# A change to a kernel

A Trainium2 kernel in Tile for eight cores. Each change is traced through the code before it is run; then its result is given, and at the end why.

## The kernel

This version passes the check below. Parts that the changes do not touch are left out, as marked.

~~~python
import numpy as np
from contextlib import ExitStack
import concourse.bass as bass
from concourse import mybir
from concourse.masks import make_identity
AF = mybir.ActivationFunctionType
ALU = mybir.AluOpType
BF16 = mybir.dt.bfloat16
F16 = mybir.dt.float16
F32 = mybir.dt.float32
F32R = mybir.dt.float32r
GROUPS = [list(range(8))]
NB = 396
NI = 3168
NT = 25
def input_shard_spec():
    c = ("core_a", "core_b", "hbm")
    return {
        "L0_attn_a_wq": (None, c, None),
        "L0_attn_a_wk": (None, c, None),
        "L0_attn_a_wv": (None, c, None),
        "L0_ffn_w1": (c, None, None),
# ... lines 23 to 28 left out
def _expert_selector():
    sel = np.zeros((17, NI), np.float32)
    for r in range(8):
        sel[2 * r, NB * r:NB * r + 176] = 1.0
        sel[2 * r + 1, NB * r + 176:NB * r + 352] = 1.0
        sel[16, NB * r + 352:NB * r + NB] = 1.0
    return sel
def _block_selector():
    sel = np.zeros((16, 1024), np.float32)
    for i in range(8):
        sel[i, 128 * i:128 * i + 128] = 1.0
        sel[8 + i, 128 * i:128 * i + 128] = 1.0
    return sel
class Kernel:
    def __init__(self, tc, ins, outs, es):
        self.tc, self.nc, self.ins, self.outs = tc, tc.nc, ins, outs
        self.sb = es.enter_context(tc.sbuf_pool(name="sb", bufs=1))
    def tile(self, shape, dtype, name):
        return self.sb.tile(shape, dtype, name=name)
    def atile(self, shape, dtype, name):
        return self.sa.tile(shape, dtype, name=name)
    def exchange(self, out, src, **pattern):
        with self.tc.collective(replica_groups=GROUPS, shared_outs=[out], sems=1) as cc:
            (recv,) = cc.sems
            inc = cc.remote_dma_broadcast_einops(out, src, remote_sem=recv, **pattern)
            cc.wait_inc(recv, inc, acquire=[out])
    def constants(self):
        nc = self.nc
        self.idb = self.tile([128, 128], BF16, "idb")
        make_identity(nc, self.idb[:])
        self.cmean = self.atile([128, 1], BF16, "cmean")
        nc.vector.memset(self.cmean[:], 1.0 / 256)
        self.cneg = self.atile([128, 1], BF16, "cneg")
        nc.vector.memset(self.cneg[:], -1.0)
        self.shift = self.tile([128, 1], F32, "shift")
        nc.vector.memset(self.shift[:], -32.0)
        self.onesb = self.tile([128, 128], BF16, "onesb")
        nc.vector.memset(self.onesb[:], 1.0)
        self.onesr = self.atile([128, 128], F32R, "onesr")
        nc.vector.tensor_copy(self.onesr[:], self.onesb[:])
        self.warm = self.tile([128, 1], F32, "warm")
        nc.scalar.activation(out=self.warm[:], in_=self.shift[:], func=AF.Exp)
    def late_constants(self):
        nc = self.nc
        self.idf = self.tile([128, 128], F32, "idf")
        nc.gpsimd.tensor_copy(self.idf[:], self.idb[:])
        self.idh = self.tile([128, 128], F16, "idh")
        nc.gpsimd.tensor_copy(self.idh[:], self.idb[:])
        self.iota = self.tile([128, 16], F32, "iota")
        nc.gpsimd.iota(self.iota[:], pattern=[[1, 16]], base=0, channel_multiplier=0,
                       allow_small_or_imprecise_dtypes=True)
    def load(self):
        nc, ins = self.nc, self.ins
        self.x = self.atile([128, 8, 256], BF16, "x")
        xr = ins["L0_attn_a_x"][0].rearrange("(t p) e -> p t e", p=128)
        for n, eng in enumerate((nc.sync, nc.scalar, nc.sync, nc.scalar)):
            eng.dma_start(out=self.x[:, 2 * n:2 * n + 2, :], in_=xr[:, 2 * n:2 * n + 2, :])
        self.wqkv = self.atile([128, 2, 3, 256], BF16, "wqkv")
        for n, (key, eng) in enumerate((("wq", nc.sync), ("wk", nc.scalar), ("wv", nc.sync))):
            eng.dma_start(out=self.wqkv[:, :, n, :],
                          in_=ins["L0_attn_a_" + key].rearrange("(k p) h d -> p k (h d)", p=128))
        self.qks = self.atile([128, 2], BF16, "qks")
        nc.gpsimd.dma_start(out=self.qks[:, 0:1], in_=ins["L0_attn_a_q_scale"][:].unsqueeze(1))
        nc.gpsimd.dma_start(out=self.qks[:, 1:2], in_=ins["L0_attn_a_k_scale"][:].unsqueeze(1))
        blocks = nc.inline_tensor(_block_selector(), name="block_selector")
        self.bsel = self.atile([16, 1024], BF16, "bsel")
        nc.gpsimd.dma_start(out=self.bsel[:], in_=blocks[:, :])
        self.wn = []
        for n, (key, skey) in enumerate((("w1", "sw1"), ("w3", "sw3"))):
            t = self.atile([99, 4, 256], BF16, f"wn{n}")
            w = ins["L0_ffn_" + key].rearrange("e i d -> (e i) d")
            nc.sync.dma_start(out=t[:, 0:3, :], in_=w[0:297, :].rearrange("(t p) d -> p t d", p=99))
            nc.sync.dma_start(out=t[0:55, 3, :], in_=w[297:352, :])
            nc.sync.dma_start(out=t[55:99, 3, :], in_=ins["L0_ffn_" + skey][:, :])
            self.wn.append(t)
        self.w2n = self.atile([32, 8, NB], BF16, "w2n")
        for e in range(2):
            nc.sync.dma_start(out=self.w2n[:, :, 176 * e:176 * e + 176],
                              in_=ins["L0_ffn_w2"].rearrange("(r e) d i -> e d r i", e=2)[e])
        nc.sync.dma_start(out=self.w2n[:, :, 352:NB], in_=ins["L0_ffn_sw2"].rearrange("d (r i) -> d r i", r=8))
        self.gn = self.atile([16, 256], BF16, "gn")
        nc.sync.dma_start(out=self.gn[:], in_=ins["L0_ffn_gate_w"][:, :])
        pid = nc.sync.partition_id()
        self.xown = self.tile([128, 256], BF16, "xown")
        nc.sync.dma_start(out=self.xown[:], in_=ins["L0_attn_a_x"][0][bass.ds(pid * 128, 128), :])
        self.wb = self.tile([128, 2, 3, 32], BF16, "wb")
        self.brow = self.tile([1, 3, 32], BF16, "brow")
        wa, ba = ins["L0_attn_b_w_attn"], ins["L0_attn_b_b_attn"]
        for n in range(3):
            nc.sync.dma_start(out=self.wb[:, :, n, :],
                              in_=wa[:, bass.ds(pid * 32 + 256 * n, 32)].rearrange("(k p) c -> p k c", p=128))
            nc.sync.dma_start(out=self.brow[:, n, :], in_=ba[bass.ds(pid * 32 + 256 * n, 32)].unsqueeze(0))
        self.wo = self.tile([128, 16, 256], BF16, "wo")
        nc.sync.dma_start(out=self.wo[:], in_=ins["L0_attn_a_wo"].rearrange("h d e -> d h e"))
        table = nc.inline_tensor(_expert_selector(), name="expert_selector")
        self.sel = self.tile([17, NI], F16, "sel")
        nc.gpsimd.dma_start(out=self.sel[:], in_=table[:, :])
        self.wproj = self.tile([128, 2, 256], BF16, "wproj")
        nc.sync.dma_start(out=self.wproj[:], in_=ins["L0_attn_b_w_proj"].rearrange("(k p) e -> p k e", p=128))
        self.bproj = self.tile([128, 256], BF16, "bproj")
        nc.sync.dma_start(out=self.bproj[:], in_=ins["L0_attn_b_b_proj"][:].unsqueeze(0).to_broadcast([128, 256]))
    def rsqrt(self, v, y, tag):
        nc = self.nc
        t = self.tile(list(v.shape), F32, "rsq" + tag)
        i32 = mybir.dt.int32
        nc.vector.tensor_scalar(out=t[:].bitcast(i32), in0=v.bitcast(i32), scalar1=1, scalar2=None,
                                op0=ALU.logical_shift_right)
        nc.vector.tensor_scalar(out=y.bitcast(i32), in0=t[:].bitcast(i32), scalar1=-1, scalar2=0x5F3759DF,
                                op0=ALU.mult, op1=ALU.add)
        for _ in range(3):
            nc.vector.tensor_tensor(out=t[:], in0=y, in1=y, op=ALU.mult)
            nc.vector.scalar_tensor_tensor(out=t[:], in0=t[:], scalar=-0.5, in1=v, op0=ALU.mult, op1=ALU.mult)
            nc.vector.scalar_tensor_tensor(out=y, in0=t[:], scalar=1.5, in1=y, op0=ALU.add, op1=ALU.mult)
    def attention_a(self):
        tc, nc = self.tc, self.nc
        with ExitStack() as es:
            self.ps = es.enter_context(tc.psum_pool(name="psA", bufs=1))
            self.pp = es.enter_context(tc.sbuf_pool(name="probs", bufs=3))
            self.start_a()
            fill = self.fillers()
            self.oT = []
            steps = [(h, j) for h in range(2) for j in range(8)]
            probs, acc, outp = {}, {}, {}
            def scores(n):
                h, j = steps[n]
                js = slice(128 * j, 128 * j + 128)
                s = self.ps.tile([128, 1024], F32, name="s", bufs=2)
                pairs = ((self.kh[h], self.qh[h]), (self.kh[h], self.ql[h]), (self.kl[h], self.qh[h]))
                for m, (kk, qq) in enumerate(pairs):
                    for c in range(0, 1024, 512):
                        nc.tensor.matmul(s[:, c:c + 512], lhsT=kk[:, js], rhs=qq[:, c:c + 512],
                                         start=(m == 0), stop=(m == 2))
                p = self.pp.tile([128, 1024], F32R, name="p")
                nc.scalar.activation(out=p[:], in_=s[:], func=AF.Exp, scale=self.rk[:, h, j:j + 1], bias=self.shift[:])
                probs[n] = p
                if j == 0:
                    acc[h] = self.atile([128, 1024], F32, "acc")
                elif j == 1:
                    nc.vector.tensor_tensor(out=acc[h][:], in0=probs[n - 1][:].bitcast(F32), in1=p[:].bitcast(F32), op=ALU.add)
                elif j < 7:
                    nc.vector.tensor_tensor(out=acc[h][:], in0=acc[h][:], in1=p[:].bitcast(F32), op=ALU.add)
                else:
                    self.accr = self.atile([128, 1024], F32R, "accr")
                    nc.vector.tensor_tensor(out=self.accr[:], in0=acc[h][:], in1=p[:].bitcast(F32), op=ALU.add)
            def values(n):
                h, j = steps[n]
                if j == 0:
                    outp[h] = self.ps.tile([128, 1024], F32, name="o", bufs=1)
                for c in range(0, 1024, 512):
                    nc.tensor.matmul(outp[h][:, c:c + 512], lhsT=self.v[:, j, h, :], rhs=probs[n][:, c:c + 512],
                                     start=(j == 0), stop=(j == 7))
                if j == 7:
                    oT = self.atile([128, 8, 128], F32R, "oTm")
                    rec = self.atile([128, 1024], F32, "rec")
                    for c in range(2):
                        cs = slice(512 * c, 512 * c + 512)
                        l = self.ps.tile([128, 512], F32, name="m", bufs=2)
                        nc.tensor.matmul(l[:], lhsT=self.onesr[:], rhs=self.accr[:, cs], start=True, stop=True)
                        nc.vector.reciprocal(rec[:, cs], l[:])
                        nc.vector.tensor_tensor(out=oT[:, 4 * c:4 * c + 4, :].rearrange("p s q -> p (s q)"),
                                                in0=outp[h][:, cs], in1=rec[:, cs], op=ALU.mult)
                    got = self.tile([128, 8, 128], F32R, f"oTall{h}")
                    self.exchange(got[:], oT[:], rearrange="R p S f -> S p R f")
                    self.oT.append(got)
            scores(0)
            for n in range(16):
                if n < 15:
                    scores(n + 1)
                next(fill, None)
                values(n)
            for _ in fill:
                pass
    def project_qk(self, h, which, pq, cs):
        nc = self.nc
        w = cs.stop - cs.start
        for c in range(0, w, 512):
            ns = slice(cs.start + c, cs.start + c + 512)
            col = 256 * which + 128 * h
            for k in range(2):
                nc.tensor.matmul(pq[:, c:c + 512], lhsT=self.wqkv[:, k, which, 128 * h:128 * h + 128],
                                 rhs=self.xT[:, k, ns], start=(k == 0), stop=False)
            nc.tensor.matmul(pq[:, c:c + 512], lhsT=self.crow[:, col:col + 128], rhs=self.mrow[:, ns],
                             start=False, stop=True)
        nc.scalar.activation(out=self.sq[h][which][:, cs], in_=pq[:, 0:w], func=AF.Square)
        if which == 1:
            nc.scalar.copy(self.kh[h][:, cs], pq[:, 0:w])
            nc.vector.tensor_tensor(out=self.kl[h][:, cs], in0=pq[:, 0:w], in1=self.kh[h][:, cs], op=ALU.subtract)
    def square_sums(self, h, which, small):
        for i in range(8):
            self.nc.tensor.matmul(small[:, which, i, :], lhsT=self.sq[h][which][:, 128 * i:128 * i + 128],
                                  rhs=self.onesr[:, 0:2], start=(which == 1 and i == 0), stop=True,
                                  skip_group_check=True)
    def norms(self, h, small):
        nc = self.nc
        ms = self.atile([128, 2, 8], F32, f"ms{h}")
        nc.vector.scalar_tensor_tensor(out=ms[:], in0=small[:, :, :, 0], scalar=1.0 / 128,
                                       in1=self.eps2[:].unsqueeze(1).to_broadcast([128, 2, 8]), op0=ALU.mult, op1=ALU.add)
        r = self.atile([128, 2, 8], F32, f"r{h}")
        self.rsqrt(ms[:], r[:], f"n{h}")
        nc.vector.tensor_copy(self.rk[:, h, :], r[:, 1, :])
        hl = self.atile([128, 16], BF16, f"hl{h}")
        nc.vector.tensor_copy(hl[:, 0:8], r[:, 0, :])
        nc.vector.tensor_tensor(out=hl[:, 8:16], in0=r[:, 0, :], in1=hl[:, 0:8], op=ALU.subtract)
        tr = self.ps.tile([128, 512], BF16, name="m", bufs=2)
        nc.tensor.transpose(tr[0:16, 0:128], hl[:], self.idb[:])
        rT = self.atile([16, 128], BF16, f"rT{h}")
        nc.vector.tensor_copy(rT[:], tr[0:16, 0:128])
        return rT
    def spread(self, rT, out, blocks):
        for n, i in enumerate(blocks):
            self.nc.tensor.matmul(out[:, 128 * n:128 * n + 128], lhsT=self.bsel[:, 128 * i:128 * i + 128], rhs=rT[:],
                                  start=(n % 4 == 0), stop=True, skip_group_check=True)
    def values_a(self, pair):
        nc = self.nc
        pv = self.ps.tile([128, 512], F32, name="m", bufs=2)
        for n in range(2):
            i = 2 * pair + n
            out = pv[:, 256 * n:256 * n + 256]
            for k in range(2):
                nc.tensor.matmul(out, lhsT=self.xT[:, k, 128 * i:128 * i + 128], rhs=self.wqkv[:, k, 2, :],
                                 start=(k == 0), stop=False, skip_group_check=True)
            nc.tensor.matmul(out, lhsT=self.mrow[:, 128 * i:128 * i + 128], rhs=self.crow[:, 512:768],
                             start=False, stop=True, skip_group_check=True)
        for n in range(2):
            i = 2 * pair + n
            nc.scalar.activation(out=self.v[:, i, :, :], in_=pv[:, 256 * n:256 * n + 256].rearrange("p (h d) -> p h d", h=2),
                                 func=AF.Copy, scale=self.rstd[:, i:i + 1])
    def start_a(self):
        nc, ps = self.nc, self.ps
        self.xT = self.atile([128, 2, 1024], BF16, "xT")
        self.kh, self.kl, self.qh, self.ql = ([self.atile([128, 1024], BF16, f"{n}{h}") for h in range(2)]
                                              for n in ("kh", "kl", "qh", "ql"))
        self.sq = [[self.atile([128, 1024], F32R, f"sq{h}{w}") for w in range(2)] for h in range(2)]
        self.v = self.atile([128, 8, 2, 128], F32R, "v")
        self.rk = self.atile([128, 2, 8], F32, "rk")
        self.mrow = self.atile([1, 1024], F32R, "mrow")
# ... lines 265 to 268 left out
        veps = self.atile([128, 8], F32, "veps")
        self.rstd = self.atile([128, 8], F32, "rstd")
        self.eps2 = self.atile([128, 8], F32, "eps2")
        def stats(i):
            nc.vector.bn_stats(out=st[:, i, :], in_=self.x[:, i, :])
            nc.vector.bn_aggr(out=mv[:, i, :], in_=st[:, i, :])
        for n in range(2):
            tr = ps.tile([128, 2, 512], BF16, name="m", bufs=2)
# ... lines 277 to 280 left out
            eng = nc.scalar.copy if n == 0 else nc.vector.tensor_copy
            eng(self.xT[:, :, 512 * n:512 * n + 512], tr[:])
        rows = ps.tile([128, 1024], F32, name="o", bufs=1)
        for n in range(2):
            for k in range(2):
                nc.tensor.matmul(rows[0:1, 512 * n:512 * n + 512], lhsT=self.cmean[:],
                                 rhs=self.xT[:, k, 512 * n:512 * n + 512], start=(k == 0), stop=(k == 1))
        nc.scalar.copy(self.mrow[:], rows[0:1, :])
        cols = ps.tile([128, 1024], F32, name="s", bufs=2)
        for c in range(0, 768, 384):
            for k in range(2):
                nc.tensor.matmul(cols[0:1, 512 * (c // 384):512 * (c // 384) + 384], lhsT=self.cneg[:],
                                 rhs=self.wqkv[:, k, :, :].rearrange("p n c -> p (n c)")[:, c:c + 384],
                                 start=(k == 0), stop=(k == 1))
        nc.vector.tensor_copy(self.crow[:].rearrange("p (a c) -> p a c", a=2),
                              cols[0:1, :].rearrange("p (a c) -> p a c", a=2)[:, :, 0:384])
        nc.vector.tensor_tensor(out=self.qkscale[:], in0=self.qks[:, 0:1], in1=self.qks[:, 1:2], op=ALU.mult)
        for i in range(8):
            stats(i)
        nc.vector.tensor_scalar(out=veps[:], in0=mv[:, :, 1], scalar1=1e-5, scalar2=None, op0=ALU.add)
        nc.vector.tensor_scalar(out=self.eps2[:], in0=veps[:], scalar1=1e-6, scalar2=None, op0=ALU.mult)
        whole = slice(0, 1024)
        small = ps.tile([128, 2, 8, 2], F32, name="m", bufs=2)
        pk = ps.tile([128, 1024], F32, name="s", bufs=2)
        self.project_qk(0, 1, pk, whole)
        pq = ps.tile([128, 1024], F32, name="s", bufs=2)
        self.project_qk(0, 0, pq, whole)
        self.square_sums(0, 1, small)
        self.rsqrt(veps[:], self.rstd[:], "v")
        self.square_sums(0, 0, small)
        rT = self.norms(0, small)
        for pair in range(2):
            self.values_a(pair)
        b = ps.tile([128, 1024], F32, name="o", bufs=1)
        self.spread(rT, b, range(8))
        qn = self.atile([128, 1024], F32, "qn")
# ... lines 317 to 324 left out
    def fillers(self):
        nc, ps = self.nc, self.ps
        self.values_a(2)
        self.values_a(3)
        self.late_constants()
        yield
        for n in range(2):
            pk = ps.tile([128, 512], F32, name="m", bufs=2)
            self.project_qk(1, 1, pk, slice(512 * n, 512 * n + 512))
            yield
        qs = self.atile([128, 1024], F32, "qs")
        for n in range(2):
            cs = slice(512 * n, 512 * n + 512)
            pq = ps.tile([128, 512], F32, name="m", bufs=2)
            self.project_qk(1, 0, pq, cs)
            nc.vector.tensor_scalar(out=qs[:, cs], in0=pq[:], scalar1=self.qkscale[:], scalar2=None, op0=ALU.mult)
            if n == 0:
                yield
        small = ps.tile([128, 2, 8, 2], F32, name="m", bufs=2)
        self.square_sums(1, 1, small)
        self.square_sums(1, 0, small)
        rT = self.norms(1, small)
        yield
        qn = self.atile([128, 1024], F32, "qn")
        for n in range(2):
            cs = slice(512 * n, 512 * n + 512)
            b = ps.tile([128, 512], F32, name="m", bufs=2)
# ... lines 352 to 355 left out
        yield
        self.wT_mine = self.atile([128, 4, NB], BF16, "wT_mine")
        for n in range(2):
            for k in range(2):
                pw = ps.tile([128, 512], BF16, name="m", bufs=2)
# ... lines 361 to 367 left out
        self.W = self.tile([128, 4, 8, NB], BF16, "W")
# ... lines 369 to 373 left out
        pw = ps.tile([128, 1024], BF16, name="m", bufs=2)
# ... lines 375 to 380 left out
        self.W2 = self.tile([128, 8, NT, 32], BF16, "W2")
# ... lines 382 to 384 left out
        pg = ps.tile([128, 512], BF16, name="m", bufs=2)
        self.gT = self.tile([128, 2, 16], BF16, "gT")
# ... lines 387 to 389 left out
        self.wbp = self.tile([128, 2, 2, 128], BF16, "wbp")
# ... lines 391 to 398 left out
        pb = ps.tile([128, 512], F32, name="m", bufs=2)
# ... lines 400 to 402 left out
        nc.tensor.matmul(pb[:, 2:34], lhsT=self.onesb[0:1, :], rhs=self.brow[:, 2, :], start=False, stop=True,
                         skip_group_check=True)
        self.bias_b = self.tile([128, 34], F32, "bias_b")
        nc.scalar.copy(self.bias_b[:], pb[:, 0:34])
        self.wor = self.tile([128, 16, 256], F32R, "wor")
        nc.gpsimd.tensor_copy(self.wor[:], self.wo[:])
        yield
    def project_a(self):
        tc, nc = self.tc, self.nc
        x2 = self.tile([128, 256], F32, "x2")
        with tc.psum_pool(name="psC", bufs=1) as ps:
            y = ps.tile([128, 256], F32, name="y")
            for n in range(16):
                h, r = n // 8, n % 8
                nc.tensor.matmul(y[:], lhsT=self.oT[h][:, r, :], rhs=self.wor[:, 2 * r + h, :],
                                 start=(n == 0), stop=(n == 15))
            nc.vector.tensor_tensor(out=x2[:], in0=y[:], in1=self.xown[:], op=ALU.add)
        return x2
    def layernorm(self, x, tag):
        nc = self.nc
        st = self.tile([128, 6], F32, "lst" + tag)
        mv = self.tile([128, 2], F32, "lmv" + tag)
        ve = self.tile([128, 1], F32, "lve" + tag)
        r = self.tile([128, 1], F32, "lr" + tag)
        xn = self.tile([128, 256], F32, "lxn" + tag)
        nc.vector.bn_stats(out=st[:], in_=x[:])
        nc.vector.bn_aggr(out=mv[:], in_=st[:])
        nc.vector.tensor_scalar(out=ve[:], in0=mv[:, 1:2], scalar1=1e-5, scalar2=None, op0=ALU.add)
        self.rsqrt(ve[:], r[:], "l" + tag)
        nc.vector.tensor_scalar(out=xn[:], in0=x[:], scalar1=mv[:, 0:1], scalar2=r[:], op0=ALU.subtract, op1=ALU.mult)
        return xn
    def ffn(self, x, tag, out_dtype):
        tc, nc = self.tc, self.nc
        xn = self.layernorm(x, "f" + tag)
        hi = self.tile([128, 2, 128], F16, "hi" + tag)
        lo = self.tile([128, 2, 128], F16, "lo" + tag)
        out = self.tile([128, 256], out_dtype, "ffo" + tag)
        with ExitStack() as es:
            ps = es.enter_context(tc.psum_pool(name="psF" + tag, bufs=1))
            wk = es.enter_context(tc.sbuf_pool(name="wkF" + tag, bufs=2))
            tr = ps.tile([128, 2, 128], F32, name="t", bufs=1)
# ... lines 444 to 447 left out
            lg = ps.tile([128, 16], F32, name="t", bufs=1)
# ... lines 449 to 453 left out
            ls = wk.tile([128, 16], F32, name="ls")
            nc.vector.tensor_copy(ls[:], lg[:])
            m8 = wk.tile([128, 8], F32, name="m8")
            nc.vector.max(out=m8[:], in_=ls[:])
            i8 = wk.tile([128, 8], mybir.dt.uint32, name="i8")
            nc.vector.max_index(out=i8[:], in_max=m8[:], in_values=ls[:])
            i2 = wk.tile([128, 2], F32, name="i2")
            nc.vector.tensor_copy(i2[:], i8[:, 0:2])
            neg = wk.tile([128, 1], F32, name="neg")
            nc.vector.tensor_scalar(out=neg[:], in0=m8[:, 0:1], scalar1=-1.0, scalar2=None, op0=ALU.mult)
            ex = wk.tile([128, 16], F32, name="ex")
            sm = wk.tile([128, 1], F32, name="sm")
            nc.scalar.activation(out=ex[:], in_=ls[:], func=AF.Exp, bias=neg[:], accum_out=sm[:])
            rs = wk.tile([128, 1], F32, name="rs")
            nc.vector.reciprocal(rs[:], sm[:])
            oh = wk.tile([128, 16], F32, name="oh")
# ... lines 470 to 472 left out
            w = wk.tile([128, 17], F32, name="w")
# ... lines 474 to 476 left out
            pw = ps.tile([17, 128], F32, name="t", bufs=1)
            nc.tensor.transpose(pw[:], w[:], self.idf[:])
            wT = wk.tile([17, 128], F16, name="wT")
            nc.scalar.copy(wT[:], pw[:])
            Wf = self.W[:].rearrange("p w r i -> p w (r i)")
            y = ps.tile([128, 256], F32, name="y", bufs=1)
            hs = {}
            def up(g):
                ts = range(4 * g, min(4 * g + 4, NT))
                n = 128 * len(ts)
                h = ps.tile([128, 2, 512], F32, name="h", bufs=2)
                b = ps.tile([128, 512], F32, name="b", bufs=2)
# ... lines 489 to 500 left out
                s = wk.tile([128, 512], F32, name="silu")
                nc.scalar.activation(out=s[0:m, 0:n], in_=h[0:m, 0, 0:n], func=AF.Silu)
                u = wk.tile([128, 512], F32, name="u")
                nc.vector.tensor_tensor(out=u[0:m, 0:n], in0=s[0:m, 0:n], in1=h[0:m, 1, 0:n], op=ALU.mult)
                hh = wk.tile([128, 512], F16, name="hh")
                nc.vector.tensor_tensor(out=hh[0:m, 0:n], in0=u[0:m, 0:n], in1=b[0:m, 0:n], op=ALU.mult)
                hs[g] = hh
            def down(g):
                for t in range(4 * g, min(4 * g + 4, NT)):
                    m = min(128, NI - 128 * t)
                    nc.tensor.matmul(y[:], lhsT=hs[g][0:m, 128 * (t % 4):128 * (t % 4) + 128],
                                     rhs=self.W2[0:m, :, t, :], start=(t == 0), stop=(t == NT - 1))
# ... lines 513 to 519 left out
    def attention_b(self, x):
        tc, nc = self.tc, self.nc
        xn = self.layernorm(x, "b")
        xb = self.tile([128, 256], F32, "xb")
        nc.gpsimd.tensor_tensor(out=xb[:], in0=x[:], in1=self.bproj[:], op=ALU.add)
        bqk = self.bias_b
        xnT = self.tile([128, 2, 128], F16, "xnT")
        out = self.tile([128, 256], F32, "x4")
        with ExitStack() as es:
            ps = es.enter_context(tc.psum_pool(name="psD", bufs=1))
            tr = ps.tile([128, 2, 128], F32, name="m", bufs=2)
# ... lines 531 to 533 left out
            xa = self.tile([128, 8, 256], F16, "xnTall")
            self.exchange(xa[:], xnT[:].rearrange("p k t -> p (k t)"), repeat="R p f -> S p R f")
            xav = xa[:].rearrange("p r (k t) -> p r k t", k=2)
            qk = [self.tile([128, 1024], F16, f"bq{n}") for n in range(2)]
            for half in range(2):
                for n in (1, 0):
                    pq = ps.tile([128, 512], F32, name="m", bufs=2)
# ... lines 541 to 548 left out
            pv = ps.tile([128, 8, 32], F32, name="m", bufs=2)
# ... lines 550 to 555 left out
            vb = self.tile([128, 8, 2, 17], F16, "vb")
# ... lines 557 to 560 left out
            o = ps.tile([128, 2, 8, 17], F32, name="o", bufs=1)
# ... lines 562 to 564 left out
            def scores(n):
                j, h = steps[n]
                width = 1024 - 128 * j
                s = ps.tile([128, 1024], F32, name="s", bufs=2)
                for c in range(0, width, 512):
                    w = min(512, width - c)
                    g = 32 * (h + 2 * ((c // 512) % 2))
                    nc.tensor.matmul(s[:, c:c + w], lhsT=qk[1][g:g + 16, 128 * j:128 * j + 128],
                                     rhs=qk[0][g:g + 16, 128 * j + c:128 * j + c + w], start=True, stop=True)
                p = pp.tile([128, 1024], BF16, name="p")
                nc.scalar.activation(out=p[:, 0:width], in_=s[:, 0:width], func=AF.Exp)
                nc.gpsimd.affine_select(out=p[:, 0:128], in_=p[:, 0:128], pattern=[[1, 128]],
                                        compare_op=ALU.is_ge, fill=0.0, base=0, channel_multiplier=-1)
                probs[n] = p
            def values(n):
                j, h = steps[n]
                for i in list(range(j + 1, 8)) + [j]:
                    nc.tensor.matmul(o[:, h, i, :], lhsT=probs[n][:, 128 * (i - j):128 * (i - j) + 128],
                                     rhs=vb[:, j, h, :], start=(n == 0 and i == 1), stop=(i == j),
                                     skip_group_check=True)
# ... lines 585 to 589 left out
            l16 = self.tile([128, 2, 8], F32, "l16")
            nc.vector.tensor_scalar(out=l16[:], in0=o[:, :, :, 16], scalar1=16.0, scalar2=None, op0=ALU.mult)
            rec = self.tile([128, 2, 8], F32, "recb")
            nc.vector.reciprocal(rec[:], l16[:])
            on = self.tile([128, 8, 2, 16], F16, "onb")
# ... lines 595 to 597 left out
            ob = self.tile([128, 8, 32], F16, "ob")
            self.exchange(ob[:], on[:].rearrange("p i h d -> p i (h d)"), rearrange="R p S f -> S p R f")
            obf = ob[:].rearrange("p r c -> p (r c)")
            trh = ps.tile([128, 2, 128], F16, name="m", bufs=2)
            for k in range(2):
                nc.tensor.transpose(trh[:, k, :], obf[:, 128 * k:128 * k + 128], self.idh[:])
            obT = self.tile([128, 2, 128], F16, "obT")
            nc.vector.tensor_copy(obT[:], trh[:])
            y = ps.tile([128, 256], F32, name="o", bufs=1)
# ... lines 607 to 610 left out
    def store(self, x):
        nc = self.nc
        every = self.tile([128, 8, 256], BF16, "every")
        self.exchange(every[:], x[:], repeat="R p f -> S p R f")
        dst = self.outs[0][0].rearrange("(r p) e -> p r e", p=128)
        nc.sync.dma_start(out=dst[:, 0:4, :], in_=every[:, 0:4, :])
        nc.scalar.dma_start(out=dst[:, 4:8, :], in_=every[:, 4:8, :])
def kernel(tc, ins, outs):
    with ExitStack() as es:
        k = Kernel(tc, ins, outs, es)
        with tc.sbuf_pool(name="sa", bufs=1) as k.sa:
            k.load()
            k.constants()
            k.attention_a()
        with tc.sbuf_pool(name="sl", bufs=1) as k.sb:
            x2 = k.project_a()
            x3 = k.ffn(x2, "1", F32)
            x4 = k.attention_b(x3)
            x5 = k.ffn(x4, "2", BF16)
            k.store(x5)
~~~

## The check

Each version is built for the chip and then run in the instruction-level simulator with its race detector on. The run must end, and the outputs must be finite and agree with the reference within bounds. A version can fail by a data race, a semaphore race, a deadlock, NaN or inf, wrong values, a read of memory that it has not written, or a refusal by the build. The simulator fills memory that was never written with NaN and refuses most reads of bytes that still belong to an earlier tile. Tile gives a tile its slot at its first write; tiles of one tag take their slots in the order in which the code first writes them, while other ready work may be reordered; a deadlock over slots is found when the kernel is built. The race detector takes semaphore waits and drains, with what follows from them, as order. Queue order serves between TensorE's matmuls and transposes, except in the row-tile case below; on another engine it does not order a compute instruction's write after an earlier compute instruction's read, whatever the distance. It also counts as data races, when nothing orders them, two engines on one PSUM bank and 32-partition quadrant, reads included; two matmuls from different row tiles of one tiling mode into one bank and quadrant; and two Pool instructions in which different Q7 cores both read or both write the same 16 partitions, the cores being counted from each operand's start partition. A wait on an engine's compute instruction covers its earlier compute instructions. Most reads of SBUF or PSUM bytes last written under another tensor's name are refused, padding included.

## Change 1, to the kernel above

~~~diff
--- before.py
+++ after.py
@@ -54,18 +54,21 @@
             cc.wait_inc(recv, inc, acquire=[out])
     def constants(self):
         nc = self.nc
+        self.onesb = self.tile([128, 512], BF16, "onesb")
+        nc.vector.memset(self.onesb[:], 1.0)
         self.idb = self.tile([128, 128], BF16, "idb")
-        make_identity(nc, self.idb[:])
+        nc.gpsimd.affine_select(out=self.idb[:], in_=self.onesb[:, 0:128], pattern=[[-1, 128]],
+                                compare_op=ALU.is_equal, fill=0.0, base=0, channel_multiplier=1)
         self.cmean = self.atile([128, 1], BF16, "cmean")
         nc.vector.memset(self.cmean[:], 1.0 / 256)
         self.cneg = self.atile([128, 1], BF16, "cneg")
         nc.vector.memset(self.cneg[:], -1.0)
         self.shift = self.tile([128, 1], F32, "shift")
         nc.vector.memset(self.shift[:], -32.0)
-        self.onesb = self.tile([128, 128], BF16, "onesb")
-        nc.vector.memset(self.onesb[:], 1.0)
+        self.mhalf = self.tile([128, 8], F32, "mhalf")
+        nc.vector.memset(self.mhalf[:], -0.5)
         self.onesr = self.atile([128, 128], F32R, "onesr")
-        nc.vector.tensor_copy(self.onesr[:], self.onesb[:])
+        nc.vector.tensor_copy(self.onesr[:], self.onesb[:, 0:128])
         self.warm = self.tile([128, 1], F32, "warm")
         nc.scalar.activation(out=self.warm[:], in_=self.shift[:], func=AF.Exp)
     def late_constants(self):
@@ -88,11 +91,11 @@
             eng.dma_start(out=self.wqkv[:, :, n, :],
                           in_=ins["L0_attn_a_" + key].rearrange("(k p) h d -> p k (h d)", p=128))
         self.qks = self.atile([128, 2], BF16, "qks")
-        nc.gpsimd.dma_start(out=self.qks[:, 0:1], in_=ins["L0_attn_a_q_scale"][:].unsqueeze(1))
-        nc.gpsimd.dma_start(out=self.qks[:, 1:2], in_=ins["L0_attn_a_k_scale"][:].unsqueeze(1))
+        nc.sync.dma_start(out=self.qks[:, 0:1], in_=ins["L0_attn_a_q_scale"][:].unsqueeze(1))
+        nc.sync.dma_start(out=self.qks[:, 1:2], in_=ins["L0_attn_a_k_scale"][:].unsqueeze(1))
         blocks = nc.inline_tensor(_block_selector(), name="block_selector")
         self.bsel = self.atile([16, 1024], BF16, "bsel")
-        nc.gpsimd.dma_start(out=self.bsel[:], in_=blocks[:, :])
+        nc.sync.dma_start(out=self.bsel[:], in_=blocks[:, :])
         self.wn = []
         for n, (key, skey) in enumerate((("w1", "sw1"), ("w3", "sw3"))):
             t = self.atile([99, 4, 256], BF16, f"wn{n}")
@@ -122,7 +125,7 @@
         nc.sync.dma_start(out=self.wo[:], in_=ins["L0_attn_a_wo"].rearrange("h d e -> d h e"))
         table = nc.inline_tensor(_expert_selector(), name="expert_selector")
         self.sel = self.tile([17, NI], F16, "sel")
-        nc.gpsimd.dma_start(out=self.sel[:], in_=table[:, :])
+        nc.sync.dma_start(out=self.sel[:], in_=table[:, :])
         self.wproj = self.tile([128, 2, 256], BF16, "wproj")
         nc.sync.dma_start(out=self.wproj[:], in_=ins["L0_attn_b_w_proj"].rearrange("(k p) e -> p k e", p=128))
         self.bproj = self.tile([128, 256], BF16, "bproj")
@@ -135,25 +138,25 @@
                                 op0=ALU.logical_shift_right)
         nc.vector.tensor_scalar(out=y.bitcast(i32), in0=t[:].bitcast(i32), scalar1=-1, scalar2=0x5F3759DF,
                                 op0=ALU.mult, op1=ALU.add)
-        for _ in range(3):
+        for _ in range(2):
             nc.vector.tensor_tensor(out=t[:], in0=y, in1=y, op=ALU.mult)
             nc.vector.scalar_tensor_tensor(out=t[:], in0=t[:], scalar=-0.5, in1=v, op0=ALU.mult, op1=ALU.mult)
             nc.vector.scalar_tensor_tensor(out=y, in0=t[:], scalar=1.5, in1=y, op0=ALU.add, op1=ALU.mult)
     def attention_a(self):
         tc, nc = self.tc, self.nc
         with ExitStack() as es:
-            self.ps = es.enter_context(tc.psum_pool(name="psA", bufs=1))
+            self.ps = ps = es.enter_context(tc.psum_pool(name="psA", bufs=1))
             self.pp = es.enter_context(tc.sbuf_pool(name="probs", bufs=3))
             self.start_a()
             fill = self.fillers()
             self.oT = []
             steps = [(h, j) for h in range(2) for j in range(8)]
-            probs, acc, outp = {}, {}, {}
+            probs, acc, outp, sums = {}, {}, {}, {}
             def scores(n):
                 h, j = steps[n]
                 js = slice(128 * j, 128 * j + 128)
-                s = self.ps.tile([128, 1024], F32, name="s", bufs=2)
-                pairs = ((self.kh[h], self.qh[h]), (self.kh[h], self.ql[h]), (self.kl[h], self.qh[h]))
+                s = ps.tile([128, 1024], F32, name="s", bufs=2)
+                pairs = ((self.kh[h], self.qh[h]), (self.kl[h], self.qh[h]), (self.kh[h], self.ql[h]))
                 for m, (kk, qq) in enumerate(pairs):
                     for c in range(0, 1024, 512):
                         nc.tensor.matmul(s[:, c:c + 512], lhsT=kk[:, js], rhs=qq[:, c:c + 512],
@@ -161,43 +164,66 @@
                 p = self.pp.tile([128, 1024], F32R, name="p")
                 nc.scalar.activation(out=p[:], in_=s[:], func=AF.Exp, scale=self.rk[:, h, j:j + 1], bias=self.shift[:])
                 probs[n] = p
-                if j == 0:
+                if j == 1:
                     acc[h] = self.atile([128, 1024], F32, "acc")
-                elif j == 1:
                     nc.vector.tensor_tensor(out=acc[h][:], in0=probs[n - 1][:].bitcast(F32), in1=p[:].bitcast(F32), op=ALU.add)
-                elif j < 7:
+                elif 1 < j < 6:
                     nc.vector.tensor_tensor(out=acc[h][:], in0=acc[h][:], in1=p[:].bitcast(F32), op=ALU.add)
-                else:
+                elif j == 6:
                     self.accr = self.atile([128, 1024], F32R, "accr")
                     nc.vector.tensor_tensor(out=self.accr[:], in0=acc[h][:], in1=p[:].bitcast(F32), op=ALU.add)
             def values(n):
                 h, j = steps[n]
                 if j == 0:
-                    outp[h] = self.ps.tile([128, 1024], F32, name="o", bufs=1)
+                    outp[h] = ps.tile([128, 1024], F32, name="o", bufs=1)
+                if j == 7:
+                    l = sums[h] = ps.tile([128, 8, 2], F32, name="m", bufs=2)
+                    for m, part in enumerate((self.accr, probs[n])):
+                        for i in range(8):
+                            nc.tensor.matmul(l[:, i, :], lhsT=part[:, 128 * i:128 * i + 128], rhs=self.onesr[:, 0:2],
+                                             start=(m == 0 and i == 0), stop=(m == 1), skip_group_check=True)
                 for c in range(0, 1024, 512):
                     nc.tensor.matmul(outp[h][:, c:c + 512], lhsT=self.v[:, j, h, :], rhs=probs[n][:, c:c + 512],
                                      start=(j == 0), stop=(j == 7))
-                if j == 7:
-                    oT = self.atile([128, 8, 128], F32R, "oTm")
-                    rec = self.atile([128, 1024], F32, "rec")
-                    for c in range(2):
-                        cs = slice(512 * c, 512 * c + 512)
-                        l = self.ps.tile([128, 512], F32, name="m", bufs=2)
-                        nc.tensor.matmul(l[:], lhsT=self.onesr[:], rhs=self.accr[:, cs], start=True, stop=True)
-                        nc.vector.reciprocal(rec[:, cs], l[:])
-                        nc.vector.tensor_tensor(out=oT[:, 4 * c:4 * c + 4, :].rearrange("p s q -> p (s q)"),
-                                                in0=outp[h][:, cs], in1=rec[:, cs], op=ALU.mult)
-                    got = self.tile([128, 8, 128], F32R, f"oTall{h}")
-                    self.exchange(got[:], oT[:], rearrange="R p S f -> S p R f")
-                    self.oT.append(got)
+            def reciprocals(h):
+                rec = self.atile([128, 8], F32, f"rec{h}")
+                nc.vector.reciprocal(rec[:], sums[h][:, :, 0])
+                hl = self.split(rec[:], f"o{h}")
+                ou = self.atile([128, 1024], F32, "qn")
+                nc.scalar.copy(ou[:], outp[h][:])
+                return hl, ou
+            def normalise(h, hl, ou):
+                rT = self.rows(hl, f"o{h}")
+                oT = self.atile([128, 8, 128], F32R, f"oTm")
+                if h == 1:
+                    b = ps.tile([128, 1024], F32, name="s", bufs=2)
+                for c in range(2):
+                    cs = slice(512 * c, 512 * c + 512)
+                    bc = b[:, cs] if h == 1 else ps.tile([128, 512], F32, name="m", bufs=2)[:]
+                    self.spread(rT, bc, range(4 * c, 4 * c + 4))
+                    nc.vector.tensor_tensor(out=oT[:, 4 * c:4 * c + 4, :].rearrange("p s q -> p (s q)"),
+                                            in0=ou[:, cs], in1=bc, op=ALU.mult)
+                got = self.tile([128, 8, 128], F32R, f"oTall{h}")
+                self.exchange(got[:], oT[:], rearrange="R p S f -> S p R f")
+                self.oT.append(got)
             scores(0)
             for n in range(16):
                 if n < 15:
                     scores(n + 1)
+                if n == 8:
+                    normalise(0, *pending)
                 next(fill, None)
                 values(n)
-            for _ in fill:
-                pass
+                if n == 7:
+                    pending = reciprocals(0)
+            pending = reciprocals(1)
+            y = ps.tile([128, 256], F32, name="m", bufs=2)
+            for r in range(8):
+                nc.tensor.matmul(y[:], lhsT=self.oT[0][:, r, :], rhs=self.wor[:, 2 * r, :], start=(r == 0), stop=False)
+            normalise(1, *pending)
+            for r in range(8):
+                nc.tensor.matmul(y[:], lhsT=self.oT[1][:, r, :], rhs=self.wor[:, 2 * r + 1, :], start=False, stop=(r == 7))
+            nc.vector.tensor_tensor(out=self.x2[:], in0=y[:], in1=self.xown[:], op=ALU.add)
     def project_qk(self, h, which, pq, cs):
         nc = self.nc
         w = cs.stop - cs.start
@@ -212,26 +238,33 @@
         nc.scalar.activation(out=self.sq[h][which][:, cs], in_=pq[:, 0:w], func=AF.Square)
         if which == 1:
             nc.scalar.copy(self.kh[h][:, cs], pq[:, 0:w])
-            nc.vector.tensor_tensor(out=self.kl[h][:, cs], in0=pq[:, 0:w], in1=self.kh[h][:, cs], op=ALU.subtract)
-    def square_sums(self, h, which, small):
+    def square_sums(self, h, which):
+        nc = self.nc
+        small = self.ps.tile([128, 8, 2], F32, name="m", bufs=2)
         for i in range(8):
-            self.nc.tensor.matmul(small[:, which, i, :], lhsT=self.sq[h][which][:, 128 * i:128 * i + 128],
-                                  rhs=self.onesr[:, 0:2], start=(which == 1 and i == 0), stop=True,
-                                  skip_group_check=True)
-    def norms(self, h, small):
-        nc = self.nc
-        ms = self.atile([128, 2, 8], F32, f"ms{h}")
-        nc.vector.scalar_tensor_tensor(out=ms[:], in0=small[:, :, :, 0], scalar=1.0 / 128,
-                                       in1=self.eps2[:].unsqueeze(1).to_broadcast([128, 2, 8]), op0=ALU.mult, op1=ALU.add)
-        r = self.atile([128, 2, 8], F32, f"r{h}")
+            nc.tensor.matmul(small[:, i, :], lhsT=self.sq[h][which][:, 128 * i:128 * i + 128], rhs=self.onesr[:, 0:2],
+                             start=(i == 0), stop=True, skip_group_check=True)
+        ms = self.atile([128, 8], F32, f"ms{h}{which}")
+        nc.vector.scalar_tensor_tensor(out=ms[:], in0=small[:, :, 0], scalar=1.0 / 128, in1=self.eps2[:],
+                                       op0=ALU.mult, op1=ALU.add)
+        return ms
+    def split(self, r, tag):
+        nc = self.nc
+        hl = self.atile([128, 16], BF16, "hl" + tag)
+        nc.vector.tensor_copy(hl[:, 0:8], r)
+        nc.vector.tensor_tensor(out=hl[:, 8:16], in0=r, in1=hl[:, 0:8], op=ALU.subtract)
+        return hl
+    def q_norms(self, h, ms):
+        r = self.atile([128, 8], F32, f"rq{h}")
         self.rsqrt(ms[:], r[:], f"n{h}")
-        nc.vector.tensor_copy(self.rk[:, h, :], r[:, 1, :])
-        hl = self.atile([128, 16], BF16, f"hl{h}")
-        nc.vector.tensor_copy(hl[:, 0:8], r[:, 0, :])
-        nc.vector.tensor_tensor(out=hl[:, 8:16], in0=r[:, 0, :], in1=hl[:, 0:8], op=ALU.subtract)
+        return self.split(r[:], f"q{h}")
+    def k_norms(self, h, ms):
+        self.nc.gpsimd.tensor_tensor(out=self.rk[:, h, :], in0=ms[:], in1=self.mhalf[:], op=ALU.pow)
+    def rows(self, hl, tag):
+        nc = self.nc
         tr = self.ps.tile([128, 512], BF16, name="m", bufs=2)
         nc.tensor.transpose(tr[0:16, 0:128], hl[:], self.idb[:])
-        rT = self.atile([16, 128], BF16, f"rT{h}")
+        rT = self.atile([16, 128], BF16, "rT" + tag)
         nc.vector.tensor_copy(rT[:], tr[0:16, 0:128])
         return rT
     def spread(self, rT, out, blocks):
@@ -272,6 +305,11 @@
         def stats(i):
             nc.vector.bn_stats(out=st[:, i, :], in_=self.x[:, i, :])
             nc.vector.bn_aggr(out=mv[:, i, :], in_=st[:, i, :])
+        idle = ps.tile([128, 1024], F32, name="s", bufs=2)
+        for n in range(7):
+            nc.tensor.matmul(idle[:, 0:512], lhsT=self.onesb[:, 0:128], rhs=self.onesb[:], start=True, stop=True)
+        for i in range(2):
+            stats(i)
         for n in range(2):
             tr = ps.tile([128, 2, 512], BF16, name="m", bufs=2)
             for i in range(4):
@@ -280,39 +318,39 @@
                                         self.idb[:])
             eng = nc.scalar.copy if n == 0 else nc.vector.tensor_copy
             eng(self.xT[:, :, 512 * n:512 * n + 512], tr[:])
-        rows = ps.tile([128, 1024], F32, name="o", bufs=1)
-        for n in range(2):
-            for k in range(2):
-                nc.tensor.matmul(rows[0:1, 512 * n:512 * n + 512], lhsT=self.cmean[:],
-                                 rhs=self.xT[:, k, 512 * n:512 * n + 512], start=(k == 0), stop=(k == 1))
-        nc.scalar.copy(self.mrow[:], rows[0:1, :])
-        cols = ps.tile([128, 1024], F32, name="s", bufs=2)
-        for c in range(0, 768, 384):
-            for k in range(2):
-                nc.tensor.matmul(cols[0:1, 512 * (c // 384):512 * (c // 384) + 384], lhsT=self.cneg[:],
-                                 rhs=self.wqkv[:, k, :, :].rearrange("p n c -> p (n c)")[:, c:c + 384],
-                                 start=(k == 0), stop=(k == 1))
+            if n == 0:
+                cols = ps.tile([128, 1024], F32, name="s", bufs=2)
+                for c in range(0, 768, 384):
+                    for k in range(2):
+                        nc.tensor.matmul(cols[0:1, 512 * (c // 384):512 * (c // 384) + 384], lhsT=self.cneg[:],
+                                         rhs=self.wqkv[:, k, :, :].rearrange("p n c -> p (n c)")[:, c:c + 384],
+                                         start=(k == 0), stop=(k == 1))
         nc.vector.tensor_copy(self.crow[:].rearrange("p (a c) -> p a c", a=2),
                               cols[0:1, :].rearrange("p (a c) -> p a c", a=2)[:, :, 0:384])
+        rows = ps.tile([128, 1024], F32, name="o", bufs=1)
+        for n in range(2):
+            ns = slice(512 * n, 512 * n + 512)
+            for k in range(2):
+                nc.tensor.matmul(rows[0:1, ns], lhsT=self.cmean[:], rhs=self.xT[:, k, ns], start=(k == 0), stop=(k == 1))
+            nc.scalar.copy(self.mrow[:, ns], rows[0:1, ns])
         nc.vector.tensor_tensor(out=self.qkscale[:], in0=self.qks[:, 0:1], in1=self.qks[:, 1:2], op=ALU.mult)
-        for i in range(8):
+        for i in range(2, 8):
             stats(i)
         nc.vector.tensor_scalar(out=veps[:], in0=mv[:, :, 1], scalar1=1e-5, scalar2=None, op0=ALU.add)
         nc.vector.tensor_scalar(out=self.eps2[:], in0=veps[:], scalar1=1e-6, scalar2=None, op0=ALU.mult)
+        nc.gpsimd.tensor_tensor(out=self.rstd[:], in0=veps[:], in1=self.mhalf[:], op=ALU.pow)
         whole = slice(0, 1024)
-        small = ps.tile([128, 2, 8, 2], F32, name="m", bufs=2)
+        pq = ps.tile([128, 1024], F32, name="s", bufs=2)
+        self.project_qk(0, 0, pq, whole)
         pk = ps.tile([128, 1024], F32, name="s", bufs=2)
         self.project_qk(0, 1, pk, whole)
-        pq = ps.tile([128, 1024], F32, name="s", bufs=2)
-        self.project_qk(0, 0, pq, whole)
-        self.square_sums(0, 1, small)
-        self.rsqrt(veps[:], self.rstd[:], "v")
-        self.square_sums(0, 0, small)
-        rT = self.norms(0, small)
-        for pair in range(2):
-            self.values_a(pair)
+        hl = self.q_norms(0, self.square_sums(0, 0))
+        self.values_a(0)
+        self.k_norms(0, self.square_sums(0, 1))
+        nc.vector.tensor_tensor(out=self.kl[0][:], in0=pk[:], in1=self.kh[0][:], op=ALU.subtract)
+        self.values_a(1)
         b = ps.tile([128, 1024], F32, name="o", bufs=1)
-        self.spread(rT, b, range(8))
+        self.spread(self.rows(hl, "q0"), b, range(8))
         qn = self.atile([128, 1024], F32, "qn")
         bs = self.atile([128, 1024], F32, "qs")
         for c in range(2):
@@ -322,28 +360,26 @@
                                            op0=ALU.mult, op1=ALU.mult)
             nc.scalar.copy(self.qh[0][:, cs], qn[:, cs])
             nc.vector.tensor_tensor(out=self.ql[0][:, cs], in0=qn[:, cs], in1=self.qh[0][:, cs], op=ALU.subtract)
+        self.values_a(2)
+        self.values_a(3)
     def fillers(self):
         nc, ps = self.nc, self.ps
-        self.values_a(2)
-        self.values_a(3)
-        self.late_constants()
-        yield
-        for n in range(2):
-            pk = ps.tile([128, 512], F32, name="m", bufs=2)
-            self.project_qk(1, 1, pk, slice(512 * n, 512 * n + 512))
-            yield
         qs = self.atile([128, 1024], F32, "qs")
         for n in range(2):
             cs = slice(512 * n, 512 * n + 512)
             pq = ps.tile([128, 512], F32, name="m", bufs=2)
             self.project_qk(1, 0, pq, cs)
             nc.vector.tensor_scalar(out=qs[:, cs], in0=pq[:], scalar1=self.qkscale[:], scalar2=None, op0=ALU.mult)
-            if n == 0:
-                yield
-        small = ps.tile([128, 2, 8, 2], F32, name="m", bufs=2)
-        self.square_sums(1, 1, small)
-        self.square_sums(1, 0, small)
-        rT = self.norms(1, small)
+            yield
+        hl = self.q_norms(1, self.square_sums(1, 0))
+        for n in range(2):
+            cs = slice(512 * n, 512 * n + 512)
+            pk = ps.tile([128, 512], F32, name="m", bufs=2)
+            self.project_qk(1, 1, pk, cs)
+            nc.vector.tensor_tensor(out=self.kl[1][:, cs], in0=pk[:], in1=self.kh[1][:, cs], op=ALU.subtract)
+            yield
+        self.k_norms(1, self.square_sums(1, 1))
+        rT = self.rows(hl, "q1")
         yield
         qn = self.atile([128, 1024], F32, "qn")
         for n in range(2):
@@ -353,6 +389,9 @@
             nc.vector.tensor_tensor(out=qn[:, cs], in0=qs[:, cs], in1=b[:], op=ALU.mult)
             nc.scalar.copy(self.qh[1][:, cs], qn[:, cs])
             nc.vector.tensor_tensor(out=self.ql[1][:, cs], in0=qn[:, cs], in1=self.qh[1][:, cs], op=ALU.subtract)
+        yield
+        yield
+        self.late_constants()
         yield
         self.wT_mine = self.atile([128, 4, NB], BF16, "wT_mine")
         for n in range(2):
@@ -407,17 +446,6 @@
         self.wor = self.tile([128, 16, 256], F32R, "wor")
         nc.gpsimd.tensor_copy(self.wor[:], self.wo[:])
         yield
-    def project_a(self):
-        tc, nc = self.tc, self.nc
-        x2 = self.tile([128, 256], F32, "x2")
-        with tc.psum_pool(name="psC", bufs=1) as ps:
-            y = ps.tile([128, 256], F32, name="y")
-            for n in range(16):
-                h, r = n // 8, n % 8
-                nc.tensor.matmul(y[:], lhsT=self.oT[h][:, r, :], rhs=self.wor[:, 2 * r + h, :],
-                                 start=(n == 0), stop=(n == 15))
-            nc.vector.tensor_tensor(out=x2[:], in0=y[:], in1=self.xown[:], op=ALU.add)
-        return x2
     def layernorm(self, x, tag):
         nc = self.nc
         st = self.tile([128, 6], F32, "lst" + tag)
@@ -428,7 +456,7 @@
         nc.vector.bn_stats(out=st[:], in_=x[:])
         nc.vector.bn_aggr(out=mv[:], in_=st[:])
         nc.vector.tensor_scalar(out=ve[:], in0=mv[:, 1:2], scalar1=1e-5, scalar2=None, op0=ALU.add)
-        self.rsqrt(ve[:], r[:], "l" + tag)
+        nc.gpsimd.tensor_tensor(out=r[:], in0=ve[:], in1=self.mhalf[:, 0:1], op=ALU.pow)
         nc.vector.tensor_scalar(out=xn[:], in0=x[:], scalar1=mv[:, 0:1], scalar2=r[:], op0=ALU.subtract, op1=ALU.mult)
         return xn
     def ffn(self, x, tag, out_dtype):
@@ -618,13 +646,13 @@
 def kernel(tc, ins, outs):
     with ExitStack() as es:
         k = Kernel(tc, ins, outs, es)
+        k.x2 = k.tile([128, 256], F32, "x2")
         with tc.sbuf_pool(name="sa", bufs=1) as k.sa:
+            k.constants()
             k.load()
-            k.constants()
             k.attention_a()
         with tc.sbuf_pool(name="sl", bufs=1) as k.sb:
-            x2 = k.project_a()
-            x3 = k.ffn(x2, "1", F32)
+            x3 = k.ffn(k.x2, "1", F32)
             x4 = k.attention_b(x3)
             x5 = k.ffn(x4, "2", BF16)
             k.store(x5)
~~~

### Trace

1. The hunks, in the diff's order.
 - `constants`: `onesb` grows from [128,128] to [128,512] and is set first. `idb` now comes from a Pool `affine_select` over `onesb[:, 0:128]`. `mhalf` [128,8] F32 is new. `onesr` copies `onesb[:, 0:128]`.
 - `load`: the DMAs of `qks` (two), `bsel` and `sel` move from `nc.gpsimd` to `nc.sync`.
 - `rsqrt`: two Newton rounds instead of three.
 - `attention_a`: row sums become [128,8,2] tiles of tag "m". `reciprocals` and `normalise` are new. The output projection moves in and writes `x2`.
 - `project_qk`, `square_sums`, `split`, `q_norms`, `k_norms`, `rows`: reworked, with `rk` from a Pool `pow`.
 - `start_a`: idle matmuls in an "s" tile, `cols` before `rows`, `rstd` from a Pool `pow`.
 - `fillers`: reordered, with `late_constants` later.
 - `layernorm`: `pow` on Pool. `kernel`: `x2` is made early, and `constants` runs before `load`.

2. New producers in `constants`. `nc.vector.memset(self.onesb[:], 1.0)` fills all 512 columns before `affine_select` reads 0:128. The pattern `[[-1, 128]]` with `channel_multiplier=1` gives p - c, and `is_equal` keeps the 1.0 only on the diagonal and fills 0 elsewhere. That is an identity, in SBUF on both sides. `mhalf` is written before any `pow`. `self.sa` exists because the `with` binds `k.sa` before `k.constants()`. This closes.

3. Who else reads `onesb`, now four times as wide? The idle matmul uses `lhsT=self.onesb[:, 0:128]` and `rhs=self.onesb[:]`: K=128, M=128, N=512, out `idle[:, 0:512]`, one bank. That is consistent. `onesr` slices to 128.
 - The bias matmul in `fillers` is printed and no hunk touches it: `nc.tensor.matmul(pb[:, 2:34], lhsT=self.onesb[0:1, :], rhs=self.brow[:, 2, :], start=False, stop=True,`.
 - Before the change, `lhsT` was [1,128], so M=128 and the output was [128,32], matching `pb[:, 2:34]`.
 - After it, `lhsT` is [1,512], so the product is 512 x 32 while the output has 128 partitions. The stationary operand has 512 columns.
 - The Trainium skill's TensorE page gives the array as 128x128 and the stationary operand as 128x128. So the operand is illegal, and it does not match its output either. This matmul cannot be built. The trace reaches it on the fillers' last section, since `next(fill, None)` runs 16 times.

4. Does the generator get that far? Yields after the change: Q halves 2 (two trips), K halves 2 (4), after `rows` 1 (5), the two bare yields and the one after `late_constants`. The first of the bare pair replaces nothing, and the old yield after the `qn` loop now follows `late_constants`. That is 8 by then. Sections after `wT_mine` have yields partly in left-out lines, so the exact total cannot be formed. `self.wor` is written in the final section and read by the closing projection at `rhs=self.wor[:, 2 * r, :]`, so the section must be reached for the kernel to make sense, and the bias line stands in front of it.

5. The DMAs moved to `nc.sync`. `_block_selector` returns `np.zeros((16, 1024), np.float32)` and `_expert_selector` `np.zeros((17, NI), np.float32)`; neither is altered. `inline_tensor` receives those arrays directly, so the DRAM side is float32.
 - The destinations are `self.bsel` BF16 and `self.sel` F16.
 - Is `nc.sync.dma_start(out=self.bsel[:], in_=blocks[:, :])` a legal copy? The source dtype differs from the destination dtype, so it is a cast. The Trainium skill's DMA page says a cast during DMA is possible only from GpSimd (SWDGE), and that this is enforced at build time. SP is HWDGE.
 - The old lines used `nc.gpsimd`, which served the cast. The new `bsel` line is therefore refused, and the `sel` line likewise.
 - For `qks`, the dtype of the scale inputs is not printed, so nothing is concluded there.

6. PSUM in the new `attention_a`. Tags: "s" 2 x 2 banks, "o" 1 x 2, "m" 2 x 1, eight in all. At the end, `sums[1]` is read by `nc.vector.reciprocal(rec[:], sums[h][:, :, 0])` before the projection tile `y` must wait for anything more. `y` keeps one "m" slot; `rows` takes the other; for h=1 the spread takes an "s" tile, as `if h == 1:` provides. No slot cycle appears in the printed lines.

7. The sums group. `start=(m == 0 and i == 0)` clears the bank once. The other seven first writes find clear bits and overwrite, and m=1 adds. Columns are disjoint, 2 per i. `accr` covers j=0..6 and `probs[n]` is j=7. All eight blocks are counted. This closes.

8. Pool `pow`. `self.rk[:, h, :]`, `ms`, `mhalf`, `veps`, `rstd` are all SBUF, so the rule that GpSimd cannot touch PSUM is met. `ms` is formed on Vector from PSUM and carries one PSUM input. The Trainium skill does not say which ALU operations Pool takes, so this rests open but is not needed.

9. Names and order. `pending` is set at n == 7 and read at n == 8 by `normalise(0, *pending)`. `self.oT[0]` is appended there, before the projection. `k.x2` is taken from the outer pool, so it outlives `sa`. `kl[0]` is formed after `kh[0]` in `start_a`, and `kl[1]` per half after `project_qk`. These close.

10. Weighing. Two faults are certain on every schedule and both belong to the build. The first met is in `load`: a float32 table cast to BF16 by a DMA on the sync queue, followed by the F16 one. Behind it stands the [1,512] stationary operand in `fillers`. Deadlocks, races and values cannot come before them. Lines left out of `start_a`, `fillers`, `ffn` and `attention_b` do not affect either. The forecast is that the build refuses the kernel.

Verdict before the run: the build refuses it (chance of passing: 3 in 100).

### Result

The version was refused by the build.

~~~text
ValueError: only gpsimd can initiate dmas that cast (dtypes that differ, or float32r to float32r), but attempted to cast in_=AP(tensor=DRamTensorHandle(name='block_selector', shape=VecI64([16, 1024]), dtype=dt.float32, base_partition=0, manual_sbuf_range=None, manual_base_name=None, donated_from=None), offset=0, ap=[[1024, 16], [1, 1024]], const_val=None, runtime_checks=(), dep_tracking_offset=None) to out=AP(tensor=Tile(name='bsel_129', shape=VecI64([128, 1024]), dtype=dt.bfloat16, base_partition=0, manual_sbuf_range=None, manual_base_name=None, donated_from=None), offset=0, ap=[[1024, 16], [1, 1024]], const_val=None, runtime_checks=(), dep_tracking_offset=None)
~~~

## Trying a fix

Step 5 found this: `block_selector`, dt.float32 [16, 1024], meets bfloat16 `bsel_129` in a sync DMA; the `sel` line repeats the slip. Both return to `nc.gpsimd`. Step 3's 512-column operand is mended at the source: `onesb` becomes a 128-column view, so likely left-out readers keep their width.

~~~diff
--- before.py
+++ after.py
@@ -55,6 +55,7 @@
     def constants(self):
         nc = self.nc
-        self.onesb = self.tile([128, 512], BF16, "onesb")
-        nc.vector.memset(self.onesb[:], 1.0)
+        self.ones = self.tile([128, 512], BF16, "ones")
+        nc.vector.memset(self.ones[:], 1.0)
+        self.onesb = self.ones[:, 0:128]
         self.idb = self.tile([128, 128], BF16, "idb")
         nc.gpsimd.affine_select(out=self.idb[:], in_=self.onesb[:, 0:128], pattern=[[-1, 128]],
@@ -96,5 +97,5 @@
         blocks = nc.inline_tensor(_block_selector(), name="block_selector")
         self.bsel = self.atile([16, 1024], BF16, "bsel")
-        nc.sync.dma_start(out=self.bsel[:], in_=blocks[:, :])
+        nc.gpsimd.dma_start(out=self.bsel[:], in_=blocks[:, :])
         self.wn = []
         for n, (key, skey) in enumerate((("w1", "sw1"), ("w3", "sw3"))):
@@ -126,5 +127,5 @@
         table = nc.inline_tensor(_expert_selector(), name="expert_selector")
         self.sel = self.tile([17, NI], F16, "sel")
-        nc.sync.dma_start(out=self.sel[:], in_=table[:, :])
+        nc.gpsimd.dma_start(out=self.sel[:], in_=table[:, :])
         self.wproj = self.tile([128, 2, 256], BF16, "wproj")
         nc.sync.dma_start(out=self.wproj[:], in_=ins["L0_attn_b_w_proj"].rearrange("(k p) e -> p k e", p=128))
@@ -308,5 +309,5 @@
         idle = ps.tile([128, 1024], F32, name="s", bufs=2)
         for n in range(7):
-            nc.tensor.matmul(idle[:, 0:512], lhsT=self.onesb[:, 0:128], rhs=self.onesb[:], start=True, stop=True)
+            nc.tensor.matmul(idle[:, 0:512], lhsT=self.onesb[:, 0:128], rhs=self.ones[:], start=True, stop=True)
         for i in range(2):
             stats(i)
~~~

Both casting table loads go to the one queue that may cast, and the `qks` copies on sync were already built before the refusal. Every reader of `onesb` sees 128 columns, and the idle matmul reads 512. No space is added. The risks left were hidden by the first refusal: `pow` on Pool, its values, and whether 16 steps exhaust the fillers now that the closing drain is gone. They are moderate, so passing is more likely than not. Chance of passing: 77 in 100.

The patched version passed the check.

The passing run confirms that the patched version builds and gives values within bounds, with no race; it was not run on a chip. The patch cures both faults. It gives up the sync queue for the `bsel` and `sel` loads. Tables of the tiles' own dtypes, made in `_block_selector` and `_expert_selector`, are another place to mend. No run tested the width hunk alone, and its remark on left-out readers was a guess.

## Why change 1 failed

The rule that decides the case is the build's: only DMAs issued from GpSimd may cast. The Trainium skill's DMA page ties a cast to SWDGE in the same way. Before the change, `nc.gpsimd` issued both table loads, so their casts were legal. The width rule is that the columns of `lhsT` give the output's partitions, at most 128; a 128-column `onesb` met it before. The build refuses this version, so no program exists and nothing reaches a chip.

The trace in hindsight. Step 5 decided it, and it named the first refused line correctly.

Step 3's second fault was not run, since the build stopped earlier. The patched version does not have it, because `onesb` is a 128-column view there. That the builder would refuse the wide operand remains likely.

The doubt about the `qks` dtypes is settled: the build went past both of those sync DMAs. Step 8's open `pow` on Pool is settled for the builder and simulator by the patched version. Step 4's reach of the last fillers section, which rested on left-out lines, is settled too: the closing projection reads `self.wor`, and that run passed without the old drain.

To carry over. When a DMA is moved from the gpsimd queue to sync or scalar, compare the dtype of its DRAM source, including inline tables, with its tile. The message also counts float32r to float32r as a cast, so equal dtypes do not clear that case. When a shared constant tile is widened, check every existing full-width use of it.
